# A change to a kernel

A Trainium2 kernel in raw Bass. Each change is traced through the code before it is run; then its result is given, and at the end why.

## The inputs

From the reference program:

~~~python
kernel_name = 'mk_seq_preln_d2_jaxref_r8_bd11f4'
~~~

The reference program's inputs, by name, type and shape:

~~~text
L0_attn_x: float32 [4, 256, 256]
L0_attn_Wqkv: float32 [256, 384]
L0_attn_bqkv: float32 [384]
L0_attn_Wout: float32 [256, 256]
L0_attn_bout: float32 [256]
L0_ffn_gate_w: float32 [32, 256]
L0_ffn_Wg: float32 [32, 256, 96]
L0_ffn_Wu: float32 [32, 256, 96]
L0_ffn_Wd: float32 [32, 96, 256]
L0_ffn_cWg: float32 [16, 256, 128]
L0_ffn_cWu: float32 [16, 256, 128]
L0_ffn_cWd: float32 [16, 128, 256]
L1_attn_w_in: float32 [256, 256]
L1_attn_b_in: float32 [256]
L1_attn_fm_in_w: float32 [1024, 256]
L1_attn_fm_conv_w: float32 [512, 4]
L1_attn_fm_conv_b: float32 [512]
L1_attn_fm_xproj_w: float32 [160, 512]
L1_attn_fm_dt_w: float32 [512, 128]
L1_attn_fm_dt_b: float32 [512]
L1_attn_fm_A_log: float32 [512, 16]
L1_attn_fm_D: float32 [512]
L1_attn_fm_out_w: float32 [256, 512]
L1_attn_bm_in_w: float32 [1024, 256]
L1_attn_bm_conv_w: float32 [512, 4]
L1_attn_bm_conv_b: float32 [512]
L1_attn_bm_xproj_w: float32 [160, 512]
L1_attn_bm_dt_w: float32 [512, 128]
L1_attn_bm_dt_b: float32 [512]
L1_attn_bm_A_log: float32 [512, 16]
L1_attn_bm_D: float32 [512]
L1_attn_bm_out_w: float32 [256, 512]
L1_attn_ln_g: float32 [256]
L1_attn_ln_b: float32 [256]
L1_attn_w_out: float32 [256, 256]
L1_attn_b_out: float32 [256]
L1_ffn_lut: float32 [16]
L1_ffn_gate_idx: int32 [688, 256]
L1_ffn_up_idx: int32 [688, 256]
L1_ffn_down_idx: int32 [256, 688]
~~~

## The kernel

This version passes the check below. Parts that the changes do not touch are left out, as marked.

~~~python
from contextlib import ExitStack
import numpy as np
import concourse.bass as bass
from concourse import mybir
ALU = mybir.AluOpType
ACT = mybir.ActivationFunctionType
AX = mybir.AxisListType
F32 = mybir.dt.float32
F32R = mybir.dt.float32r
U32 = mybir.dt.uint32
I32 = mybir.dt.int32
P = 128
D = 256
KC = D // P
NSEQ, SEQ = 4, 256
T = NSEQ * SEQ
NB = T // P
HALF = 512
NH = T // HALF
EPS = 1e-5
HEADS, GROUPS, HD = 16, 4, 16
# ... lines 22 to 33 left out
DI, DS, DCONV, DTR = 512, 16, 4, 128
DB = DI // P
# ... lines 36 to 38 left out
FI = 688
FB = [(m * P, min(P, FI - m * P)) for m in range((FI + P - 1) // P)]
LUT = 16
LUTW = KC * FI * 2 + len(FB) * D
# ... lines 43 to 45 left out
class Core:
    def __init__(self, nc, ctx):
        self.nc, self.ctx, self.used, self.at, self.size = nc, ctx, [], {}, {}
    def sem(self, name):
        self.used.append(self.nc.alloc_semaphore(name=name))
        return self.used[-1]
# ... lines 52 to 62 left out
    def sb(self, ctx, name, shape, dt=F32):
        made = ctx.enter_context(self.nc.sbuf_tensor(name, shape, dt))
        self.size[made.name] = 4 * int(np.prod(shape[1:]))
        self.at[made.name] = self.nc.sbuf_base - self.size[made.name]
        return made
    def over(self, name, shape, under, dt=F32, skip=0):
        assert skip + np.prod(shape[1:]) * 4 <= self.size[under.name] and self.size[under.name] % 32 == 0
        return self.nc.alloc_sbuf_tensor_at(name, shape, dt, offset=self.at[under.name] + skip)
# ... lines 71 to 74 left out
        return under, self.nc.alloc_sbuf_tensor_at(over, over_shape, F32R, offset=self.nc.sbuf_base - size)
    def ps(self, ctx, name, shape):
        return ctx.enter_context(self.nc.psum_tensor(name, shape, F32))
def seq_view(ap, seg, lo):
    return ap.rearrange("p (b s) -> p b s", s=seg)[:, :, lo:lo + SEQ]
def constants(c, g):
    nc = c.nc
    s_set, s_const = c.sem("s_set"), c.sem("s_const")
    with nc.Block() as block:
        @block.gpsimd
        def _(e):
# ... lines 86 to 92 left out
            e.affine_select(out=g.ident[:, :], in_=g.ident[:, :], compare_op=ALU.not_equal, fill=1.0,
                            base=0, pattern=[[-1, P]], channel_multiplier=1).then_inc(s_const, 1)
            e.affine_select(out=g.gmask[:, :], in_=g.gmask[:, :], compare_op=ALU.is_ge, fill=0.0,
                            base=0, pattern=[[-HD, 8]], channel_multiplier=1).then_inc(s_set, 1)
            e.wait_ge(s_set, 3)
# ... lines 98 to 104 stand in the diff
    s_stat, s_aggr, s_var, s_sd, s_r, s_xn, s_tp, s_ev, s_hi, s_lo = map(
        sem, "stat aggr var sd r xn tp ev hi lo".split())
    with ExitStack() as ctx:
        taken = stats is not None
        stats = stats if taken else c.sb(ctx, name + "_stats", [P, NB, 6])
        mv = c.sb(ctx, name + "_mv", [P, NB, 2])
        sm = c.sb(ctx, name + "_sm", [P, 5, NB])
# ... lines 112 to 118 stand in the diff
                if beside:
                    beside()
            @block.vector
            def _(e):
                for n in range(NB) if not taken else ():
                    if loads:
                        e.wait_ge(loads[n // 2], 16)
                    e.bn_stats(stats[:, n, :], src[:, n, :]).then_inc(s_stat, 1)
# ... lines 127 to 149 left out
                for k in range(KC):
                    if lo is not None:
                        e.wait_ge(s_hi, k + 1)
                        e.tensor_tensor(lo[:, k, :], ps[:, k, :], hi[:, k, :].bitcast(F32),
                                        ALU.subtract).then_inc(s_lo, 1)
            @block.scalar
            def _(e):
                e.wait_ge(s_var, 1)
                e.activation(sd, var, ACT.Sqrt).then_inc(s_sd, 1)
                for k in range(KC):
                    if k in vector_copies:
                        continue
# ... lines 162 to 172 stand in the diff
            @block.tensor
            def _(e):
                for k in range(KC):
                    for n in range(NB):
                        e.wait_ge(s_xn, n + 1)
                        e.transpose(ps[:, k, n * P:(n + 1) * P], xn[:, n, k * P:(k + 1) * P],
                                    g.ident[:, :]).then_inc(s_tp, 1)
def attention(c, g, wt, beside):
    nc = c.nc
    sem = c.sem
    s_q, s_k, s_v, s_qh, s_ql, s_kf, s_kh, s_kl, s_ke, s_kd, s_ve, s_km, s_xb = map(
        sem, [f"at_{n}" for n in "q k v qh ql kf kh kl ke kd ve km xb".split()])
    s_vz, s_bn = c.sem("at_vz"), c.sem("at_bn")
    s_vc, s_pn = c.counters("at_", "vc pn", nc.gpsimd)
    s_sc, s_pt, s_pv, s_op = c.counters("at_", "sc pt pv op", nc.tensor)
    s_mx, s_pe, s_ri, s_x = c.counters("at_", "mx pe ri x", nc.vector)
    s_ex, s_oe, s_qc = c.counters("at_", "ex oe qc", nc.scalar)
    NP = 4
    U = QB * HJ
    SCORES, NORMAL, TURN, VALUES, PROJECT, RESIDUAL = 3, 4, 5, 6, 7, 8
    with ExitStack() as ctx:
# ... lines 194 to 207 left out
                def _(e):
                    beside()
# ... lines 210 to 229 left out
                def _(e):
                    e.tensor_tensor(m2[:, :], g.gmask[:, 0:GROUPS], g.gmask[:, GROUPS:], ALU.add).then_inc(s_km, 1)
                    e.wait_ge(wt.at_in, wt.at_n)
                    e.tensor_tensor(g.x[:, :, :], g.x[:, :, :],
                                    wt.bout[:, :].unsqueeze(1).broadcast_to([P, NB, D]), ALU.add).then_inc(s_xb, 1)
                @block.vector
                def _(e):
                    e.wait_ge(s_k, 1)
                    e.tensor_scalar(kf[:, :], kps[:, :], wt.bk[:, 0:1], 1.0 / HD, ALU.add, ALU.mult).then_inc(s_kf, 1)
                    e.wait_ge(s_kh, 1)
                    e.tensor_tensor(klf[:, :], kf[:, :], khf[:, :].bitcast(F32), ALU.subtract).then_inc(s_kl, 1)
                    e.wait_ge(s_kl, 1)
                    e.wait_ge(s_km, 1)
                    for i in range(GROUPS):
                        e.tensor_scalar(kl[:, i, :], klf[:, :], m2[:, i:i + 1], None, ALU.mult).then_inc(s_kd, 1)
                        e.wait_ge(s_qh, i + 1)
                        e.scalar_tensor_tensor(qs[KV:P, i, :], qps[i % 2][KV:P, :], wt.bq2[KV:P, i:i + 1],
                                               qs[KV:P, i, :].bitcast(F32), ALU.add, ALU.subtract).then_inc(s_ql, 1)
                    e.wait_ge(s_v, 1)
                    e.tensor_tensor(v[:, :, :], vps[:, :, :],
                                    wt.bv[:, :].unsqueeze(1).broadcast_to([P, NB, KV]), ALU.add).then_inc(s_ve, 1)
                @block.scalar
                def _(e):
                    e.wait_ge(s_kf, 1)
                    e.activation(khf[:, :], kf[:, :], ACT.Copy).then_inc(s_kh, 1)
                    e.wait_ge(s_km, 1)
                    for j in range(HJ):
                        e.wait_ge(s_q, j + 1)
                        e.activation(qs[:, j, :], qps[j % 2][:, :], ACT.Identity,
                                     bias=wt.bq2[:, j:j + 1]).then_inc(s_qh, 1)
                        e.wait_ge(s_kh, 1)
                        e.activation(kh[:, j, :], khf[:, :].bitcast(F32), ACT.Copy,
                                     scale=m2[:, j:j + 1]).then_inc(s_ke, 1)
# ... lines 263 to 269 left out
        ri = c.sb(ctx, "ri", [P, U, GROUPS])
# ... lines 271 to 292 left out
        with nc.Block() as block:
# ... lines 294 to 326 left out
                def turn(n, u, s):
                    e.wait_ge(s_pn, START + n + 1)
                    e.wait_ge(s_pe, START + n)
                    for kb in range(QB):
                        for gg in range(GROUPS):
                            mm = e.transpose(tps[:, kb, gg, :], prob[:, u % NP, gg, kb * P:(kb + 1) * P],
                                             g.ident[:, :])
                    mm.then_inc(s_pt, 1)
# ... lines 335 to 369 left out
                def inverse(n, u, s):
                    e.wait_ge(s_ex, START + n + 1)
                    e.reciprocal(ri[:, u, :], rs[:, u, :]).then_inc(s_ri, 1)
# ... lines 373 to 393 left out
            def _(e):
# ... lines 395 to 400 left out
                def exps(n, u, s):
                    e.wait_ge(s_mx, START + n + 1)
                    e.wait_ge(s_pt, START + n - (NP - 1))
                    for gg in range(GROUPS):
                        a = e.activation(prob[:, u % NP, gg, :], sps[:, u % 2, gg, :], ACT.Exp,
                                         bias=mx[:, u, gg:gg + 1],
# ... lines 407 to 421 left out
def routing(c, g, dram, wt, ex):
    nc = c.nc
    ex.lut_in, ex.cw_out = c.sem("ex_lut_in"), c.sem("ex_cw_out")
    s_lg, s_le, s_m8, s_ix, s_if, s_eq, s_mk, s_sh, s_ex, s_me, s_sm, s_rc, s_cw, s_pr, s_tp, s_te = map(
        c.sem, [f"rt_{n}" for n in "lg le m8 ix if eq mk sh ex me sm rc cw pr tp te".split()])
    with ExitStack() as ctx:
# ... lines 428 to 431 left out
        eq = c.sb(ctx, "eq", [P, NB, TOPK, NEXP])
        mask = c.sb(ctx, "mask", [P, NB, NEXP])
# ... lines 434 to 439 stand in the diff
            @block.sync
            def _(e):
                e.dma_start(ex.wr[:, 0, :], dram["moe_w"][0, :, :]).then_inc(ex.s_w[0], 16)
                e.dma_start(ex.lut_i[:, 0:LUTW], dram["lut_idx"]).then_inc(ex.lut_in, 16)
                e.wait_ge(s_te, 1)
                e.dma_start(dram["cw"], ex.cwT[:, :]).then_inc(ex.cw_out, 16)
            @block.tensor
            def _(e):
                e.wait_ge(wt.late_in, wt.late_n)
                for n in range(NB):
                    for k in range(KC):
# ... lines 451 to 456 stand in the diff
                    mm = e.transpose(tps[:, n * P:(n + 1) * P], cw[:, n, :], g.ident[:, :])
                mm.then_inc(s_tp, 1)
            @block.vector
            def _(e):
# ... lines 461 to 482 left out
                e.tensor_tensor(mask[:, :, :], mask[:, :, :], xp[:, :, :], ALU.mult).then_inc(s_me, 1)
                e.wait_ge(s_me, 1)
                e.tensor_reduce(sm[:, 0, :], mask[:, :, :], AX.X, ALU.add).then_inc(s_sm, 1)
# ... lines 486 to 488 left out
                e.tensor_tensor(cw[:, :, 0:NEXP], mask[:, :, :], sm[:, 1, :].unsqueeze(2)
                                .broadcast_to([P, NB, NEXP]), ALU.mult).then_inc(s_cw, 1)
                e.wait_ge(s_cw, 1)
                pair = cw[:, :, 0:NEXP].rearrange("p n (c a) -> p n c a", a=2)
# ... lines 493 to 509 stand in the diff
def expert_buffers(c, ctx):
    ex = Shared()
    ex.s_w = [c.sem(f"ex_w{k}") for k in range(MOE_K)]
    ex.s_z = c.sem("ex_z")
    ex.s_wh, = c.counters("ex_", "wh", c.nc.scalar)
    ex.s_wl, = c.counters("ex_", "wl", c.nc.vector)
    ex.wr = c.sb(ctx, "wr", [P, MOE_K, MOE_WN])
    ex.wh, ex.wl = (c.sb(ctx, n, [P, MOE_K, MOE_WN], F32R) for n in ("wh", "wl"))
    ex.ah, ex.al = (c.sb(ctx, n, [P, 3, T], F32R) for n in ("ah", "al"))
# ... lines 519 to 529 left out
def experts(c, g, dram, xh, xl, ex):
    nc = c.nc
    wr, wh, wl, ah, al, s_w, s_wh, s_wl = ex.wr, ex.wh, ex.wl, ex.ah, ex.al, ex.s_w, ex.s_wh, ex.s_wl
    ZA, ZW, split_high, split_low = ex.ZA, ex.ZW, ex.split_high, ex.split_low
    s_c = [c.sem(f"ex_c{k}") for k in range(MOE_K)]
    s_g, s_u, s_d = c.counters("ex_", "g u d", nc.tensor)
    s_tc, s_a, s_le, s_al = c.counters("ex_", "tc a le al", nc.vector)
    s_si, s_ah = c.counters("ex_", "si ah", nc.scalar)
# ... lines 538 to 540 left out
    with ExitStack() as ctx:
        cwb = c.sb(ctx, "cwb", [P, 3, T])
        si = c.sb(ctx, "si", [P, 3, T])
# ... lines 544 to 574 left out
            def _(e):
                with e.Fori(0, MOE_IT) as j:
                    for k in range(K):
                        n, s = j * K + k, ESLOT[k]
                        e.wait_ge(s_d, START + n)
                        split_high(e, (k + 1) % K, j * 16 + (16 if k < K - 1 else 32))
                        e.wait_ge(s_g, START + n + 1)
                        e.activation(gps[:, :], gps[:, :], ACT.Silu).then_inc(s_si, 1)
                        e.wait_ge(s_d, START + n + 1)
                        e.wait_ge(s_a, START + n + 1)
                        e.activation(ah[:, s, :], ups[:, :], ACT.Copy).then_inc(s_ah, 1)
                e.wait_ge(s_d, START + LAST + 2)
                e.activation(yT[:, 0, :], yps[:, 0, :], ACT.Copy).then_inc(s_ye, 1)
# ... lines 588 to 618 left out
            def _(e):
                with e.Fori(0, MOE_IT) as j:
                    for k in range(K):
                        n, s = j * K + k, ESLOT[k]
                        for q in range(2):
                            e.wait_ge(s_le, START + n * 2 + q + 1)
                            e.wait_ge(s_la, START + n * 2 + q)
                            part = g.lutw[:, k * LCH:(k + 1) * LCH]
                            e.tensor_tensor(part, part, lt[:, q, :], ALU.add).then_inc(s_la, 1)
# ... lines 628 to 666 left out
NSEG = 4
# ... lines 668 to 676 left out
NEVER = 10 ** 6
WPARTS = [slice(i * D, (i + 1) * D) for i in range(2 * DI // D)]
class Side:
    def __init__(self, program):
        self.program, self.due = program, -1
    def advance(self, step):
        while self.due <= step:
            self.due = next(self.program, NEVER)
    def finish(self):
        self.advance(NEVER - 1)
# ... lines 687 to 714 left out
    w.count = 6 * 16
# ... lines 716 to 720 left out
def mamba(c, g, dram, wt, ws, acc, hh, hl, sc):
    nc = c.nc
# ... lines 723 to 729 stand in the diff
    s_rb, s_rc = ([sem(f"row_{n}{i}") for i in range(ROWS)] for n in "bc")
    s_da, s_ub, s_sc, s_hv, s_hp, s_av, s_ap, s_sk, s_g, s_om, s_oa = map(
        sem, "da ub sc hv hp av ap sk g om oa".split())
    xi, sz, dt, u, raw, e1 = sc.xi, sc.sz, sc.dt, sc.u, sc.raw, sc.e1
    RB, RC, uB, hS, hV, hP = sc.RB, sc.RC, sc.uB, sc.hS, sc.hV, sc.hP
    with ExitStack() as ctx:
        ya = [c.ps(ctx, f"ya{i}", [P, HALF]) for i in range(2)]
# ... lines 737 to 742 stand in the diff
        def in_rows(e, k, m, to, done):
            terms = [(wp, x, q) for q in range(KC) for wp, x in ((sc.wh, hh), (sc.wh, hl), (sc.wl, hh))]
            for i, (wp, x, q) in enumerate(terms):
                if i == 3:
                    yield
                mm = e.matmul(to[:, :], wp[:, q, m * P:(m + 1) * P], x[:, q, half_of(k)], start=i == 0,
                              stop=i == len(terms) - 1)
            mm.then_inc(done, 1)
# ... lines 751 to 831 left out
        def out_tensor(e, k, t0):
            w = ws[k // 2]
            e.wait_ge(s_g, DB * (k + 1))
            e.wait_ge(s_u, DB * min(k + 2, NSEG))
            e.wait_ge(s_dtc, DB * min(k + 2, NSEG))
            for m in range(KC):
                if k + m:
                    e.wait_ge(s_oa, KC * k + m)
                for q in range(DB):
                    mm = e.matmul(S2[:, :], w.out[:, q, m * P:(m + 1) * P], sz[:, k % 2, q, :], start=q == 0,
                                  stop=q == DB - 1)
# ... lines 843 to 852 stand in the diff
            yield from project_tensor(e, k)
            yield 26
            if k == 1:
                yield from gate_tensor(e, k, [26, 28, 30, 32])
            else:
                yield from out_tensor(e, k - 2, 26)
# ... lines 859 to 1021 left out
        def split_vector(e):
            for i, p in enumerate(WPARTS):
                yield 59 + 2 * i
                e.wait_ge(s_wp, i + 1)
                e.wait_ge(s_wh, len(WPARTS) + i + 1)
                e.tensor_tensor(sc.wl[:, :, p], S0[:, :].rearrange("p (k n) -> p k n", k=KC),
                                sc.wh[:, :, p].bitcast(F32), ALU.subtract).then_inc(s_wl, 1)
        def out_vector(e, k, t0):
# ... lines 1030 to 1036 stand in the diff
            e.tensor_tensor(DTB[d][:, :], DTB[d][:, :], u[:, k % 2, d, :], ALU.add).then_inc(s_dt, 1)
            e.wait_ge(s_dt, DB * k + d + 1)
            e.tensor_tensor(u[:, k % 2, d, :], DTB[d][:, :], xi[:, k % 2, d, :], ALU.mult).then_inc(s_u, 1)
# ... lines 1040 to 1055 left out
        with nc.Block() as block:
            @block.sync
            def _(e):
# ... lines 1059 to 1061 left out
                for i in range(rows + BEHIND):
# ... lines 1063 to 1069 left out
                    if r >= 0:
                        if r >= ROWS:
                            e.wait_ge(s_hv, vector_steps(2 * (r - ROWS) + 2))
                            e.wait_ge(s_hp, pool_steps(2 * (r - ROWS) + 2))
# ... lines 1074 to 1079 stand in the diff
                e.wait_ge(ws[0].ready, ws[0].count)
                for m in range(DB):
                    for t in range(DCONV):
                        e.tensor_scalar(sc.dg[:, m, t, :], g.ident[:, :], ws[0].cvw[:, m, t:t + 1], None,
                                        ALU.mult).then_inc(s_dg, 1)
                for w in ws:
                    e.wait_ge(w.ready, w.count)
                    for d in range(DB):
                        e.tensor_scalar(w.dD[:, d, :], g.ident[:, :], w.Dv[:, d:d + 1], None,
                                        ALU.mult).then_inc(s_dd, 1)
# ... lines 1090 to 1113 left out
            def _(e):
                for h in range(NH):
                    for m in range(KC):
                        e.wait_ge(s_in, KC * h + m + 1)
                        hs = half_of(h)
                        e.activation(acc[:, m, hs], INB[h][m][:, :], ACT.Gelu,
                                     bias=wt.b_in[:, m:m + 1]).then_inc(s_h, 1)
# ... lines 1121 to 1162 left out
                def low(k):
                    for i, p in enumerate(WPARTS):
                        e.wait_ge(s_wh, i + 1)
                        e.tensor_tensor(sc.wl[:, :, p], sc.win[:, :, p], sc.wh[:, :, p].bitcast(F32),
                                        ALU.subtract).then_inc(s_wl, 1)
# ... lines 1168 to 1220 left out
            def _(e):
                def add(n, at, done):
                    return e.matmul(ya[n % 2][:, :], g.ident[:, :], at, start=False, stop=False,
                                    skip_group_check=True).then_inc(done, 1)
# ... lines 1225 to 1237 left out
                for pair in range(STEPS // PSTEP):
# ... lines 1239 to 1243 left out
                    for i, n in enumerate(summed(pair)):
# ... lines 1245 to 1251 left out
                        if on_pool(n):
                            k = pool_steps(n)
                            e.wait_ge(s_hp, k + 1)
                            add(n, hP[:, k % PBUF, :], s_ap)
                        else:
                            k = vector_steps(n)
                            e.wait_ge(s_hv, k + 1)
                            add(n, hV[:, k % CBUF, :], s_av)
# ... lines 1260 to 1399 stand in the diff
    pass
def build(nc, dram, out):
    with ExitStack() as ctx:
        c = Core(nc, ctx)
        g = Shared()
        g.x = c.sb(ctx, "x", [P, NB, D])
        g.feat = c.sb(ctx, "feat", [P, KC, T])
        g.lutw = c.sb(ctx, "lutw", [P, MOE_K * LCH])
        g.ident = c.sb(ctx, "ident", [P, P])
# ... lines 1409 to 1414 left out
        wt = Shared()
        chunks = lambda name: dram[name].rearrange("(k p) n -> p k n", p=P)
        wt.gate, wt.w_in, wt.w_out = (c.sb(ctx, n, [P, KC, w]) for n, w in
                                      (("gate", NEXP), ("w_in", D), ("w_out", D)))
        wt.b_in, wt.b_out = c.sb(ctx, "b_in", [P, KC]), c.sb(ctx, "b_out", [P, D])
        wt.ln = c.sb(ctx, "ln_gb", [P, 2, KC])
        s_x = [c.kept(f"x_in{q}") for q in range(NB // 2)]
        g.stats = c.sb(ctx, "x_stats", [P, NB, 6])
        wt.at_in, wt.late_in = c.kept("at_in"), c.kept("late_in")
        at = ctx.enter_context(ExitStack())
        wt.wq2, wt.wk2, wt.wv = (c.sb(at, n, [P, KC, w]) for n, w in (
            ("wq2", HJ * P), ("wk2", P), ("wv", KV)))
        wt.wout = c.sb(at, "wout", [P, HJ, D])
        wt.bq2, wt.bk, wt.bv, wt.bout = (c.sb(at, n, [P, w]) for n, w in (
            ("bq2", HJ), ("bk", 1), ("bv", KV), ("bout", D)))
# ... lines 1430 to 1458 left out
        with ExitStack() as moe:
            g.lut_f = c.sb(moe, "lut_f", [P, MOE_K * LCH])
            xh = c.sb(moe, "xh", [P, KC, T], F32R)
            xl = c.sb(moe, "xl", [P, KC, T], F32R)
            layernorm(c, g, "ln2", g.x, g.feat, hi=xh, lo=xl, stats=g.stats)
            ex = expert_buffers(c, moe)
            ex.lut_i = g.lut_f.bitcast(I32)
# ... lines 1466 to 1473 stand in the diff
                w.cvw, w.cvb = c.sb(mm, dr + "_cvw", [P, DB, DCONV]), c.sb(mm, dr + "_cvb", [P, DB])
                w.dtb = c.sb(mm, dr + "_dtb", [P, DB])
                w.out, w.dD = c.sb(mm, dr + "_w_o", [P, DB, D]), c.sb(mm, dr + "_dD", [P, DB, P])
            sc.wh = c.sb(mm, "wh_in", [P, KC, 2 * DI], F32R)
            sc.win, sc.wl = c.sb_twice(mm, "win", [P, KC, 2 * DI], "wl_in", [P, KC, 2 * DI])
# ... lines 1479 to 1481 left out
            sc.xi, sc.sz, sc.dt, sc.u = (c.sb(mm, n, [P, 2, DB, HALF]) for n in ("xi", "sz", "dt", "u"))
# ... lines 1483 to 1487 left out
            sc.bcr = c.over("bcr", [2 * DS, HALF], g.feat, skip=12 * HALF)
# ... lines 1489 to 1491 left out
                dt_weights(nc.sync, dram, "fm", sc)
            layernorm(c, g, "ln3", g.x, g.feat, xn=c.over("ln3_xn", [P, NB, D], sc.u), beside=first_weights)
# ... lines 1494 to 1508 stand in the diff
    from concourse.bass_utils import run_bass_kernel_spmd
    f = {k: np.asarray(v) for k, v in inputs.items()}
    def columns(v):
        return v.reshape(-1, P).T
    def by_hidden(gate, up, down, count):
        rows = count * P
        flat = [w.transpose(1, 0, 2).reshape(KC, P, count, P).transpose(2, 1, 0, 3).reshape(count, P, KC * P)
# ... lines 1516 to 1528 left out
    down = np.zeros((len(FB) * P, D), f["L1_ffn_down_idx"].dtype)
    down[:FI] = f["L1_ffn_down_idx"].T
    down = down.reshape(len(FB), P, D).transpose(1, 0, 2).reshape(P, len(FB) * D)
# ... lines 1532 to 1558 left out
~~~

## The check

Each version is built for the chip and then run in the instruction-level simulator with its race detector on. The run must end, and the outputs must be finite and agree with the reference within bounds. A version can fail by a data race, a semaphore race, a deadlock, NaN or inf, wrong values, a read of memory that it has not written, or a refusal by the build. The simulator fills memory that was never written with NaN and refuses most reads of bytes that still belong to an earlier tile. The race detector takes semaphore waits and drains, with what follows from them, as order. Queue order serves between TensorE's matmuls and transposes, except in the row-tile case below; on another engine it does not order a compute instruction's write after an earlier compute instruction's read, whatever the distance. It also counts as data races, when nothing orders them, two engines on one PSUM bank and 32-partition quadrant, reads included; two matmuls from different row tiles of one tiling mode into one bank and quadrant; and two Pool instructions in which different Q7 cores both read or both write the same 16 partitions, the cores being counted from each operand's start partition. A wait on an engine's compute instruction covers its earlier compute instructions. Most reads of SBUF or PSUM bytes last written under another tensor's name are refused, padding included.

## Change 1, to the kernel above

~~~diff
--- before.py
+++ after.py
@@ -98,7 +98,7 @@
             e.affine_select(out=g.gmask[:, :], in_=g.gmask[:, :], compare_op=ALU.is_ge, fill=0.0,
                             base=HD - 1, pattern=[[HD, 8]], channel_multiplier=-1).then_inc(s_const, 1)
             e.wait_ge(s_const, 4)
-def layernorm(c, g, name, src, feat=None, gamma=None, beta=None, hi=None, lo=None, loads=None, stats=None,
+def layernorm(c, g, name, src, feat=None, hi=None, lo=None, loads=None, stats=None,
               beside=None, xn=None):
     nc = c.nc
     sem = lambda n: c.sem(f"{name}_{n}")
@@ -112,7 +112,7 @@
         xn = c.sb(ctx, name + "_xn", [P, NB, D]) if xn is None else xn
         ps = c.ps(ctx, name + "_ps", [P, KC, T])
         var, sd, r, q = (sm[:, i, :] for i in range(4))
-        vector_copies = [1] if gamma is None and hi is None else []
+        vector_copies = [1] if hi is None else []
         with nc.Block() as block:
             @block.sync
             def _(e):
@@ -162,11 +162,8 @@
                     e.wait_ge(s_tp, NB * (k + 1))
                     if hi is not None:
                         e.activation(hi[:, k, :], ps[:, k, :], ACT.Copy).then_inc(s_hi, 1)
-                    elif gamma is None:
+                    else:
                         e.activation(feat[:, k, :], ps[:, k, :], ACT.Copy).then_inc(s_ev, 1)
-                    else:
-                        e.activation(feat[:, k, :], ps[:, k, :], ACT.Identity, bias=beta[:, k:k + 1],
-                                     scale=gamma[:, k:k + 1]).then_inc(s_ev, 1)
                 for k in range(KC) if hi is not None and feat is not None else ():
                     e.wait_ge(s_lo, k + 1)
                     e.activation(feat[:, k, :], ps[:, k, :], ACT.Copy).then_inc(s_ev, 1)
@@ -434,6 +431,9 @@
         xp = c.sb(ctx, "xp", [P, NB, NEXP])
         sm = c.sb(ctx, "rsm", [P, 2, NB])
         cw = c.sb(ctx, "cw", [P, NB, NCW])
+        gw, mean, off = c.sb(ctx, "gw", [P, KC, D]), c.sb(ctx, "mean", [P, P]), c.sb(ctx, "off", [P, KC, P])
+        wps = c.ps(ctx, "wps", [P, 2, D])
+        s_1d, s_gw, s_of, s_wp, s_wo = map(c.sem, [f"rt_{n}" for n in "1d gw of wp wo".split()])
         lps = c.ps(ctx, "lps", [P, NB, NEXP])
         tps = c.ps(ctx, "ctps", [NCW, T])
         with nc.Block() as block:
@@ -451,6 +451,14 @@
                         mm = e.matmul(lps[:, n, :], g.feat[:, k, n * P:(n + 1) * P], wt.gate[:, k, :],
                                       start=k == 0, stop=k == KC - 1)
                 mm.then_inc(s_lg, 1)
+                e.wait_ge(s_gw, KC)
+                e.wait_ge(s_1d, 1)
+                for k in range(KC):
+                    e.matmul(wps[:, 0, :], mean[:, :], gw[:, k, :], start=k == 0, stop=k == KC - 1)
+                e.wait_ge(s_of, KC)
+                for k in range(KC):
+                    mm = e.matmul(wps[:, 1, :], off[:, k, :], wt.w_out[:, k, :], start=k == 0, stop=k == KC - 1)
+                mm.then_inc(s_wp, 1)
                 e.wait_ge(s_cw, 1)
                 e.wait_ge(s_pr, 2)
                 for n in range(NB):
@@ -493,17 +501,29 @@
                 e.tensor_tensor(cw[:, :, NEXP:NCW], pair[:, :, :, 0], pair[:, :, :, 1], ALU.add).then_inc(s_pr, 1)
                 e.wait_ge(s_pr, 1)
                 e.tensor_scalar(cw[:, :, NEXP:NCW], cw[:, :, NEXP:NCW], SMALL, None, ALU.mult).then_inc(s_pr, 1)
+                e.wait_ge(s_wp, 1)
+                e.tensor_tensor(wt.w_out[:, :, :], gw[:, :, :], wps[:, 0:1, :].broadcast_to([P, KC, D]),
+                                ALU.subtract).then_inc(s_wo, 1)
+                e.scalar_tensor_tensor(wt.b_out[:, :], wps[:, 1, :], float(D), wt.b_out[:, :], ALU.mult,
+                                       ALU.add).then_inc(s_wo, 1)
                 e.wait_ge(s_tp, 1)
                 e.tensor_copy(ex.cwT[:, :], tps[:, :]).then_inc(s_te, 1)
                 ex.split_low(e, 0, 1)
             @block.gpsimd
             def _(e):
+                e.memset(mean[:, :], 1.0 / D).then_inc(s_1d, 1)
                 for zero in (ex.ah[:, ex.ZA, :], ex.al[:, ex.ZA, :], ex.wh[:, ex.ZW, :], ex.wl[:, ex.ZW, :]):
                     e.memset(zero.bitcast(F32), 0.0).then_inc(ex.s_z, 1)
                 e.memset(g.lutw[:, :], 0.0).then_inc(ex.s_z, 1)
                 e.memset(g.lut_f[:, LUTW:], 0.0).then_inc(ex.s_z, 1)
             @block.scalar
             def _(e):
+                e.wait_ge(wt.late_in, wt.late_n)
+                for k in range(KC):
+                    e.activation(gw[:, k, :], wt.w_out[:, k, :], ACT.Identity, scale=wt.ln[:, 0, k:k + 1]).then_inc(s_gw, 1)
+                e.wait_ge(s_1d, 1)
+                for k in range(KC):
+                    e.activation(off[:, k, :], mean[:, :], ACT.Identity, scale=wt.ln[:, 1, k:k + 1]).then_inc(s_of, 1)
                 ex.split_high(e, 0, 16)
                 e.wait_ge(s_sh, 1)
                 e.activation(xp[:, :, :], xp[:, :, :], ACT.Exp).then_inc(s_ex, 1)
@@ -723,7 +743,7 @@
     sem = lambda n: c.sem("mb_" + n)
     by_seq = lambda ap: ap.rearrange("p (b s) -> p b s", s=SEQ)
     s_in, s_h, s_hh, s_hl, s_wp, s_wh, s_wl = map(sem, "in h hh hl wp wh wl".split())
-    s_pad, s_A, s_dd, s_dg = map(sem, "pad A dd dg".split())
+    s_pad, s_A, s_dd, s_dg, s_res = map(sem, "pad A dd dg res".split())
     s_x, s_raw, s_c, s_cv, s_z, s_zc, s_xi, s_sz = map(sem, "x raw c cv z zc xi sz".split())
     s_xb, s_bcc, s_bc, s_xl, s_lr, s_dm, s_ab, s_e1, s_ln, s_mx, s_dt, s_dtc, s_u = map(
         sem, "xb bcc bc xl lr dm ab e1 ln mx dt dtc u".split())
@@ -737,6 +757,7 @@
         da = [c.ps(ctx, f"da{i}", [P, HALF]) for i in range(DABUF)]
         S0, S1, S2 = (c.ps(ctx, f"side{i}", [P, HALF]) for i in range(3))
         DTB = [S2, S0, S1, S2]
+        LB = [S2, S0]
         INB = [[S0, S1], [S2, da[0]]]
         half_of = lambda seg: slice(seg % 2 * HALF, (seg % 2 + 1) * HALF)
         GZ = [[ya[0], ya[1], da[1], da[2]], [S0, S2, S0, S2], [S0, S1, S0, S1], [S0, S1, S0, S1]]
@@ -843,10 +864,30 @@
                     if q == DB - 1:
                         mm.then_inc(s_om, 1)
                     yield t0 + DB * m + q + 1
+        def last_out_tensor(e):
+            k = NSEG - 1
+            w = ws[k // 2]
+            yield 46
+            e.wait_ge(s_g, DB * k + 2)
+            e.wait_ge(s_oa, KC * k)
+            for m in range(KC):
+                for q in range(2):
+                    e.matmul(LB[m][:, :], w.out[:, q, m * P:(m + 1) * P], sz[:, k % 2, q, :], start=q == 0, stop=False,
+                             skip_group_check=True)
+                    yield 47 + 2 * m + q
+            yield NEVER - 1
+            for q in range(2, DB):
+                e.wait_ge(s_g, DB * k + q + 1)
+                for m in range(KC):
+                    mm = e.matmul(LB[m][:, :], w.out[:, q, m * P:(m + 1) * P], sz[:, k % 2, q, :], start=False,
+                                  stop=q == DB - 1, skip_group_check=True)
+                    if q == DB - 1:
+                        mm.then_inc(s_om, 1)
         def side_tensor(e, seg):
             if seg == NSEG - 1:
                 yield 26
                 yield from out_tensor(e, seg - 1, 26)
+                yield from last_out_tensor(e)
                 return
             k = seg + 1
             yield 2
@@ -1030,7 +1071,8 @@
             for m in range(KC):
                 yield t0 + DB * m
                 e.wait_ge(s_om, KC * k + m + 1)
-                e.tensor_tensor(acc[:, m, half_of(k)], S2[:, :], acc[:, m, half_of(k)], ALU.add).then_inc(s_oa, 1)
+                from_bank = LB[m] if k == NSEG - 1 else S2
+                e.tensor_tensor(acc[:, m, half_of(k)], from_bank[:, :], acc[:, m, half_of(k)], ALU.add).then_inc(s_oa, 1)
         def softplus(e, k, d):
             e.wait_ge(s_ln, DB * k + d + 1)
             e.wait_ge(s_mx, DB * k + d + 1)
@@ -1074,6 +1116,8 @@
                         e.dma_start(RC[:, r % ROWS, :], row(r, DS)).then_inc(s_rc[r % ROWS], 16)
             @block.gpsimd
             def _(e):
+                e.tensor_tensor(g.x[:, :, :], g.x[:, :, :], wt.b_out[:, :].unsqueeze(1).broadcast_to([P, NB, D]),
+                                ALU.add).then_inc(s_res, 1)
                 e.memset(raw[:, :, :, 0:PADC], 0.0).then_inc(s_pad, 1)
                 e.memset(raw[:, :, :, PADC + SEQ:], 0.0).then_inc(s_pad, 1)
                 e.memset(sc.zero[:, :], 0.0).then_inc(s_pad, 1)
@@ -1260,140 +1304,236 @@
                         side.advance(pair % 2 * PSTEP + i)
                     if pair % 2:
                         side.finish()
-                Side(out_tensor(e, NSEG - 1, 0)).finish()
-def to_tokens(c, g, name, feat, tok):
+def finish(c, g, out, wt, acc):
     nc = c.nc
-    s_t, s_e = c.sem(name + "_t"), c.sem(name + "_e")
+    sem = lambda n: c.sem("fo_" + n)
+    s_t, s_z, s_bs, s_ag, s_va, s_ln, s_r, s_nw, s_x, s_xn, s_tp, s_hi, s_lo = map(
+        sem, "t z bs ag va ln r nw x xn tp hi lo".split())
+    s_lh, s_ll, s_g, s_u, s_si, s_a, s_ah, s_al, s_y, s_xo, s_o = map(
+        sem, "lh ll g u si a ah al y xo o".split())
+    M, HB = len(FB), NB // NH
+    tables = [(h, m) for h in range(NH) for m in range(M)]
+    parts = [slice(0, KC * FI), slice(KC * FI, 2 * KC * FI), slice(2 * KC * FI, LUTW)]
+    def views(w):
+        return (w[:, parts[0]].rearrange("p (k n) -> p k n", k=KC), w[:, parts[1]].rearrange("p (k n) -> p k n", k=KC),
+                w[:, parts[2]].rearrange("p (m n) -> p m n", m=M))
     with ExitStack() as ctx:
-        ps = c.ps(ctx, name + "_ps", [P, NB, D])
+        lh, ll = (c.sb(ctx, n, [P, LUTW], F32R) for n in ("lut_h", "lut_l"))
+        (gh, uh, dh), (gl, ul, dl) = views(lh), views(ll)
+        xh, xl = (c.sb(ctx, n, [P, KC, T], F32R) for n in ("ff_xh", "ff_xl"))
+        xn = c.sb(ctx, "ff_xn", [P, NB, D])
+        st, mv = c.sb(ctx, "fo_st", [P, 2, NB, 6]), c.sb(ctx, "fo_mv", [P, 2, NB, 2])
+        va, ri, qq = (c.sb(ctx, n, [P, 2, NB]) for n in ("fo_va", "fo_ri", "fo_qq"))
+        si, a = c.sb(ctx, "ff_si", [P, 2, HALF]), c.sb(ctx, "ff_a", [P, 2, HALF])
+        ah, al = (c.sb(ctx, n, [P, M, T], F32R) for n in ("ff_ah", "ff_al"))
+        pt = [c.ps(ctx, f"fo_t{h}", [P, HB, D]) for h in range(NH)]
+        pz = [c.ps(ctx, f"fo_z{h}", [P, HB, D]) for h in range(NH)]
+        flat = lambda ap: ap[:, :, :].rearrange("p n d -> p (n d)")
+        turned = [flat(p).rearrange("p (k t) -> p k t", k=KC) for p in pt]
+        gate_up = [[flat(p)[:, i * HALF:(i + 1) * HALF] for i in range(2)] for p in (pz[0], pt[0])]
+        down = [pz[1], pt[1]]
+        blocks = lambda h: slice(h * HB, (h + 1) * HB)
+        half_of = lambda h: slice(h * HALF, (h + 1) * HALF)
         with nc.Block() as block:
             @block.tensor
             def _(e):
-                for n in range(NB):
+                def turn(h):
                     for k in range(KC):
-                        mm = e.transpose(ps[:, n, k * P:(k + 1) * P], feat[:, k, n * P:(n + 1) * P], g.ident[:, :])
+                        for n in range(HB):
+                            e.wait_ge(s_xn, h * HB + n + 1)
+                            mm = e.transpose(turned[h][:, k, n * P:(n + 1) * P], xn[:, h * HB + n, k * P:(k + 1) * P],
+                                             g.ident[:, :])
+                        mm.then_inc(s_tp, 1)
+                def gates(i):
+                    h, m = tables[i]
+                    o, r = FB[m]
+                    if m == 0:
+                        e.wait_ge(s_lo, KC * (h + 1))
+                    if i >= 2:
+                        e.wait_ge(s_a, i - 1)
+                    for j, (wh, wl, sem) in enumerate(((gh, gl, s_g), (uh, ul, s_u))):
+                        terms = [(w, x, k) for w, x in ((wh, xh), (wh, xl), (wl, xh)) for k in range(KC)]
+                        for t, (w, x, k) in enumerate(terms):
+                            if i == 0 and t == 2 * KC:
+                                e.wait_ge(s_ll, j + 1)
+                            mm = e.matmul(gate_up[i % 2][j][0:r, :], w[:, k, o:o + r], x[:, k, half_of(h)],
+                                          start=t == 0, stop=t == len(terms) - 1)
+                        mm.then_inc(sem, 1)
+                def down_half(h):
+                    if h == 0:
+                        e.wait_ge(s_x, NB)
+                        e.wait_ge(s_ll, len(parts))
+                    for odd in range(2):
+                        for some in (range(M - 1), range(M - 1, M)):
+                            for n in range(odd, HB, 2):
+                                for m in some:
+                                    if n == 0:
+                                        e.wait_ge(s_al, h * M + m + 1)
+                                    r = FB[m][1]
+                                    at = slice((h * HB + n) * P, (h * HB + n + 1) * P)
+                                    for i, (x, w) in enumerate(((ah, dh), (ah, dl), (al, dh))):
+                                        mm = e.matmul(down[h][:, n, :], x[0:r, m, at], w[0:r, m, :],
+                                                      start=m + i == 0, stop=m == M - 1 and i == 2)
+                                if odd and m == M - 1:
+                                    mm.then_inc(s_y, 1)
+                for h in range(NH):
+                    for n in range(HB):
+                        at = slice((h * HB + n) * P, (h * HB + n + 1) * P)
+                        for k in range(KC):
+                            mm = e.transpose(pt[h][:, n, k * P:(k + 1) * P], acc[:, k, at], g.ident[:, :])
                     mm.then_inc(s_t, 1)
+                    for n in range(HB):
+                        at = slice((h * HB + n) * P, (h * HB + n + 1) * P)
+                        for k in range(KC):
+                            mm = e.matmul(pz[h][:, n, :], acc[:, k, at], wt.w_out[:, k, :], start=k == 0, stop=k == KC - 1)
+                    mm.then_inc(s_z, 1)
+                turn(0)
+                for i in range(len(tables)):
+                    gates(i)
+                    if i == 3:
+                        turn(1)
+                    if i == M + 1:
+                        down_half(0)
+                down_half(1)
+            @block.vector
+            def _(e):
+                def variance(l, h, count, done):
+                    e.wait_ge(s_bs, count)
+                    for n in range(h * HB, (h + 1) * HB):
+                        e.bn_aggr(mv[:, l, n, :], st[:, l, n, :]).then_inc(s_ag, 1)
+                    e.wait_ge(s_ag, done * HB)
+                    e.tensor_scalar(va[:, l, blocks(h)], mv[:, l, blocks(h), 1], EPS, None, ALU.add).then_inc(s_va, 1)
+                def inverse(l, h, count):
+                    v, r, q = (x[:, l, blocks(h)] for x in (va, ri, qq))
+                    e.wait_ge(s_r, count)
+                    e.tensor_tensor(q, r, r, ALU.mult).then_inc(s_nw, 1)
+                    e.wait_ge(s_nw, 4 * count - 3)
+                    e.tensor_tensor(q, q, v, ALU.mult).then_inc(s_nw, 1)
+                    e.wait_ge(s_nw, 4 * count - 2)
+                    e.tensor_scalar(q, q, -0.5, 1.5, ALU.mult, ALU.add).then_inc(s_nw, 1)
+                    e.wait_ge(s_nw, 4 * count - 1)
+                    e.tensor_tensor(r, r, q, ALU.mult).then_inc(s_nw, 1)
+                    e.wait_ge(s_nw, 4 * count)
+                def sums_stats(h):
+                    e.wait_ge(s_t, h + 1)
+                    for n in range(HB):
+                        e.bn_stats(st[:, 0, h * HB + n, :], pt[h][:, n, :]).then_inc(s_bs, 1)
+                def output(h):
+                    e.wait_ge(s_z, h + 1)
+                    for n in range(HB):
+                        b = h * HB + n
+                        e.scalar_tensor_tensor(g.x[:, b, :], pz[h][:, n, :], ri[:, 0, b:b + 1], g.x[:, b, :],
+                                               ALU.mult, ALU.add).then_inc(s_x, 1)
+                        e.wait_ge(s_x, b + 1)
+                        e.bn_stats(st[:, 1, b, :], g.x[:, b, :]).then_inc(s_bs, 1)
+                def normal(h):
+                    for b in range(h * HB, (h + 1) * HB):
+                        e.tensor_scalar(xn[:, b, :], g.x[:, b, :], mv[:, 1, b, 0:1], ri[:, 1, b:b + 1],
+                                        ALU.subtract, ALU.mult).then_inc(s_xn, 1)
+                def low_x(h):
+                    for k in range(KC):
+                        e.wait_ge(s_hi, h * KC + k + 1)
+                        e.tensor_tensor(xl[:, k, half_of(h)], turned[h][:, k, :], xh[:, k, half_of(h)].bitcast(F32),
+                                        ALU.subtract).then_inc(s_lo, 1)
+                def act(i):
+                    r = FB[tables[i][1]][1]
+                    e.wait_ge(s_si, i + 1)
+                    e.wait_ge(s_u, i + 1)
+                    if i >= 2:
+                        e.wait_ge(s_al, i - 1)
+                    e.tensor_tensor(a[0:r, i % 2, :], gate_up[i % 2][1][0:r, :], si[0:r, i % 2, :],
+                                    ALU.mult).then_inc(s_a, 1)
+                def low(i):
+                    h, m = tables[i]
+                    r = FB[m][1]
+                    e.wait_ge(s_ah, i + 1)
+                    e.tensor_tensor(al[0:r, m, half_of(h)], a[0:r, i % 2, :], ah[0:r, m, half_of(h)].bitcast(F32),
+                                    ALU.subtract).then_inc(s_al, 1)
+                def result(h):
+                    for n in range(HB):
+                        b = h * HB + n
+                        e.wait_ge(s_y, b // 2 + 1)
+                        e.tensor_tensor(g.x[:, b, :], down[h][:, n, :], g.x[:, b, :], ALU.add).then_inc(s_xo, 1)
+                sums_stats(0)
+                variance(0, 0, HB, 1)
+                sums_stats(1)
+                inverse(0, 0, 1)
+                output(0)
+                variance(1, 0, 3 * HB, 2)
+                variance(0, 1, 3 * HB, 3)
+                inverse(1, 0, 2)
+                normal(0)
+                inverse(0, 1, 3)
+                low_x(0)
+                output(1)
+                variance(1, 1, 4 * HB, 4)
+                act(0)
+                act(1)
+                low(0)
+                inverse(1, 1, 4)
+                normal(1)
+                for i in range(2, len(tables)):
+                    act(i)
+                    low(i - 1)
+                    if i == 3:
+                        low_x(1)
+                    if i == M + 3:
+                        result(0)
+                low(len(tables) - 1)
+                result(1)
             @block.scalar
             def _(e):
-                for q in range(2):
-                    e.wait_ge(s_t, 4 * (q + 1))
-                    e.activation(tok[:, 4 * q:4 * q + 4, :], ps[:, 4 * q:4 * q + 4, :], ACT.Copy).then_inc(s_e, 1)
-def mamba_output(c, g, wt, lh, ll):
-    nc = c.nc
-    s_mm, s_b, s_x, s_bn, s_lh, s_ll = map(c.sem, [f"mo_{n}" for n in "mm b x bn lh ll".split()])
-    parts = [slice(q * LUTW // 4, (q + 1) * LUTW // 4) for q in range(4)]
-    w, b = wt.w_out, wt.b_out
-    with ExitStack() as ctx:
-        ps = c.ps(ctx, "mo_ps", [P, NB, D])
-        with nc.Block() as block:
-            @block.tensor
-            def _(e):
-                for n in range(NB):
+                def table_high(i):
+                    e.activation(lh[:, parts[i]], g.lutw[:, parts[i]], ACT.Copy).then_inc(s_lh, 1)
+                def inverse(l, h, count):
+                    v, r = va[:, l, blocks(h)], ri[:, l, blocks(h)]
+                    e.wait_ge(s_va, count)
+                    e.activation(r, v, ACT.Ln).then_inc(s_ln, 1)
+                    e.wait_ge(s_ln, count)
+                    e.activation(r, r, ACT.Exp, scale=-0.5).then_inc(s_r, 1)
+                def high_x(h):
                     for k in range(KC):
-                        mm = e.matmul(ps[:, n, :], g.feat[:, k, n * P:(n + 1) * P], w[:, k, :],
-                                      start=k == 0, stop=k == KC - 1)
-                    if n % 2:
-                        mm.then_inc(s_mm, 1)
+                        e.wait_ge(s_tp, h * KC + k + 1)
+                        e.activation(xh[:, k, half_of(h)], turned[h][:, k, :], ACT.Copy).then_inc(s_hi, 1)
+                def silu(i):
+                    r = FB[tables[i][1]][1]
+                    e.wait_ge(s_g, i + 1)
+                    if i >= 2:
+                        e.wait_ge(s_a, i - 1)
+                    e.activation(si[0:r, i % 2, :], gate_up[i % 2][0][0:r, :], ACT.Silu).then_inc(s_si, 1)
+                def high(i):
+                    h, m = tables[i]
+                    r = FB[m][1]
+                    e.wait_ge(s_a, i + 1)
+                    e.activation(ah[0:r, m, half_of(h)], a[0:r, i % 2, :], ACT.Copy).then_inc(s_ah, 1)
+                e.preload_act_table_set("natural_log_exp_and_others")
+                table_high(0)
+                inverse(0, 0, 1)
+                table_high(1)
+                inverse(1, 0, 2)
+                inverse(0, 1, 3)
+                high_x(0)
+                table_high(2)
+                silu(0)
+                silu(1)
+                high(0)
+                e.preload_act_table_set("natural_log_exp_and_others")
+                inverse(1, 1, 4)
+                for i in range(2, len(tables)):
+                    silu(i)
+                    high(i - 1)
+                    if i == 3:
+                        high_x(1)
+                high(len(tables) - 1)
             @block.gpsimd
-            def _(e):
-                e.tensor_tensor(g.x[:, :, :], g.x[:, :, :], b[:, :].unsqueeze(1).broadcast_to([P, NB, D]),
-                                ALU.add).then_inc(s_b, 1)
-            @block.scalar
-            def _(e):
-                for p in parts:
-                    e.activation(lh[:, p], g.lutw[:, p], ACT.Copy).then_inc(s_lh, 1)
-            @block.vector
             def _(e):
                 for i, p in enumerate(parts):
                     e.wait_ge(s_lh, i + 1)
                     e.tensor_tensor(ll[:, p], g.lutw[:, p], lh[:, p].bitcast(F32), ALU.subtract).then_inc(s_ll, 1)
-                e.wait_ge(s_b, 1)
+            @block.sync
+            def _(e):
                 for n in range(NB):
-                    e.wait_ge(s_mm, n // 2 + 1)
-                    e.tensor_tensor(g.x[:, n, :], ps[:, n, :], g.x[:, n, :], ALU.add).then_inc(s_x, 1)
-                    e.wait_ge(s_x, n + 1)
-                    e.bn_stats(g.stats[:, n, :], g.x[:, n, :]).then_inc(s_bn, 1)
-def table_ffn(c, g, out, lh, ll, xh, xl):
-    nc = c.nc
-    s_g, s_u, s_si, s_a, s_ah, s_al, s_y, s_x, s_o = map(c.sem, [f"ff_{n}" for n in "g u si a ah al y x o".split()])
-    M = len(FB)
-    def views(w):
-        return (w[:, 0:KC * FI].rearrange("p (k n) -> p k n", k=KC),
-                w[:, KC * FI:2 * KC * FI].rearrange("p (k n) -> p k n", k=KC),
-                w[:, 2 * KC * FI:LUTW].rearrange("p (m n) -> p m n", m=M))
-    (gh, uh, dh), (gl, ul, dl) = views(lh), views(ll)
-    with ExitStack() as ctx:
-        si = c.sb(ctx, "ff_si", [P, 2, T])
-        a = c.sb(ctx, "ff_a", [P, 2, T])
-        ah = c.sb(ctx, "ff_ah", [P, M, T], F32R)
-        al = c.sb(ctx, "ff_al", [P, M, T], F32R)
-        ps = [c.ps(ctx, f"ff_p{i}", [P, T]) for i in range(4)]
-        def low(e, m):
-            r = FB[m][1]
-            e.wait_ge(s_ah, m + 1)
-            e.tensor_tensor(al[0:r, m, :], a[0:r, m % 2, :], ah[0:r, m, :].bitcast(F32),
-                            ALU.subtract).then_inc(s_al, 1)
-        with nc.Block() as block:
-            @block.tensor
-            def _(e):
-                for m, (o, r) in enumerate(FB):
-                    for wh, wl, b, sem in ((gh, gl, 2 * (m % 2), s_g), (uh, ul, 2 * (m % 2) + 1, s_u)):
-                        if m >= 2:
-                            e.wait_ge(s_a, m - 1)
-                        for h in range(NH):
-                            terms = [(w, x, k) for k in range(KC) for w, x in ((wh, xh), (wh, xl), (wl, xh))]
-                            for i, (w, x, k) in enumerate(terms):
-                                mm = e.matmul(ps[b][0:r, h * HALF:(h + 1) * HALF], w[:, k, o:o + r],
-                                              x[:, k, h * HALF:(h + 1) * HALF], start=i == 0, stop=i == len(terms) - 1)
-                        mm.then_inc(sem, 1)
-                e.wait_ge(s_a, M - 1)
-                for odd in range(2):
-                    for some in (range(M - 1), range(M - 1, M)):
-                        for n in range(odd, NB, 2):
-                            for m in some:
-                                if n == 0:
-                                    e.wait_ge(s_al, m + 1)
-                                r = FB[m][1]
-                                for i, (x, w) in enumerate(((ah, dh), (ah, dl), (al, dh))):
-                                    mm = e.matmul(ps[n // 4][:, (n % 4) * D:(n % 4 + 1) * D],
-                                                  x[0:r, m, n * P:(n + 1) * P], w[0:r, m, :],
-                                                  start=m + i == 0, stop=m == M - 1 and i == 2)
-                            if odd and m == M - 1:
-                                mm.then_inc(s_y, 1)
-            @block.scalar
-            def _(e):
-                def high(m):
-                    r = FB[m][1]
-                    e.wait_ge(s_a, m + 1)
-                    e.activation(ah[0:r, m, :], a[0:r, m % 2, :], ACT.Copy).then_inc(s_ah, 1)
-                for m, (o, r) in enumerate(FB):
-                    e.wait_ge(s_g, m + 1)
-                    if m >= 2:
-                        e.wait_ge(s_a, m - 1)
-                    e.activation(si[0:r, m % 2, :], ps[2 * (m % 2)][0:r, :], ACT.Silu).then_inc(s_si, 1)
-                    if m:
-                        high(m - 1)
-                high(M - 1)
-            @block.vector
-            def _(e):
-                for m, (o, r) in enumerate(FB):
-                    e.wait_ge(s_si, m + 1)
-                    e.wait_ge(s_u, m + 1)
-                    if m >= 2:
-                        e.wait_ge(s_al, m - 1)
-                    e.tensor_tensor(a[0:r, m % 2, :], ps[2 * (m % 2) + 1][0:r, :], si[0:r, m % 2, :],
-                                    ALU.mult).then_inc(s_a, 1)
-                    if m:
-                        low(e, m - 1)
-                low(e, M - 1)
-                for n in range(NB):
-                    e.wait_ge(s_y, n // 2 + 1)
-                    e.tensor_tensor(g.x[:, n, :], ps[n // 4][:, (n % 4) * D:(n % 4 + 1) * D], g.x[:, n, :],
-                                    ALU.add).then_inc(s_x, 1)
-            @block.sync
-            def _(e):
-                for n in range(NB):
-                    e.wait_ge(s_x, n + 1)
+                    e.wait_ge(s_xo, n + 1)
                     e.dma_start(out[n * P:(n + 1) * P, :], g.x[:, n, :]).then_inc(s_o, 16)
                 e.wait_ge(s_o, NB * 16)
 class Shared:
@@ -1466,8 +1606,8 @@
             routing(c, g, dram, wt, ex)
             experts(c, g, dram, xh, xl, ex)
         c.recycle()
+        acc = c.sb(ctx, "acc", [P, KC, T])
         with ExitStack() as mm:
-            acc = c.sb(mm, "acc", [P, KC, T])
             wf, wb, sc = Shared(), Shared(), Shared()
             for w, dr in ((wf, "fm"), (wb, "bm")):
                 w.A, w.Dv = c.sb(mm, dr + "_A", [P, DB, DS]), c.sb(mm, dr + "_Dv", [P, DB])
@@ -1494,15 +1634,7 @@
             with ExitStack() as banks:
                 hh, hl = (c.sb(banks, n, [P, KC, T], F32R) for n in ("hh", "hl"))
                 mamba(c, g, dram, wt, [wf, wb], acc, hh, hl, sc)
-            rt = c.over("r_tok", [P, NB, D], sc.xi)
-            to_tokens(c, g, "rt_tok", acc, rt)
-            layernorm(c, g, "lnm", rt, g.feat, gamma=wt.ln[:, 0, :], beta=wt.ln[:, 1, :])
-        with ExitStack() as ffn:
-            lh, ll = (c.sb(ffn, n, [P, LUTW], F32R) for n in ("lut_h", "lut_l"))
-            xh, xl = (c.sb(ffn, n, [P, KC, T], F32R) for n in ("ff_xh", "ff_xl"))
-            mamba_output(c, g, wt, lh, ll)
-            layernorm(c, g, "ln4", g.x, hi=xh, lo=xl, stats=g.stats)
-            table_ffn(c, g, out, lh, ll, xh, xl)
+        finish(c, g, out, wt, acc)
 def kernel(**inputs):
     import numpy as np
     import concourse.bacc as bacc
~~~

### Trace

1. Hunks in order.
 - `layernorm` loses `gamma`/`beta`; `vector_copies` depends on `hi` alone.
 - `routing` gains `gw`, `mean`, `off` (SBUF), `wps` (2 KiB of PSUM) and five semaphores, and rewrites `wt.w_out` and `wt.b_out`.
 - `mamba` gains `s_res`, `LB = [S2, S0]`, `last_out_tensor`, a bank choice in `out_vector` and a Pool add into `g.x`; the trailing `out_tensor` call goes.
 - `finish` replaces `to_tokens`, `lnm`, `mamba_output`, `ln4` and `table_ffn`, with `pt` and `pz` filling PSUM.
 - `build` moves `acc` to `ctx`.

2. `layernorm`. Both calls that used `gamma` or relied on `ln4` are removed. The remaining printed calls pass `hi`/`lo` or neither, and the `else` branch is the old `gamma is None` branch. Closed.

3. Routing arithmetic. `gw` is w_out scaled per row by gamma. `mean` holds 1/256, so `wps[:, 0]` is the column mean of `gw` on every partition. `w_out = gw - mean` gives x·w_out = (x − mean(x))·gw. `off` is beta/256, so `wps[:, 1]` times `float(D)` is beta·W, added to `b_out`. The algebra equals the old norm followed by projection, with the 1/sd left for later.

4. Routing order. Does the vector write of `w_out` overtake its readers? ACT reads it and raises `s_gw` to 2; PE waits 2, reads it for `off`, then raises `s_wp`; DVE waits `s_wp`. ACT and PE both wait `late_in`. Two groups share the `wps` bank: the first has finished before the second's start clears the bits, and the Trainium skill (PSUM) says that clearing leaves data. DVE reads only after both. Each DVE instruction has one PSUM input. `mean` is set first on Pool, so `s_1d` depends on nothing. PE's later transposes go to `ctps`, other banks. Closed.

5. Mamba Pool add. `g.x += b_out` precedes the pad memsets. Its visible readers are in `finish`, a later block. `s_res` has no waiter, as the old `to_tokens` `s_e` had none while the next block read `tok`; the block end carries the order. No printed mamba line touches `g.x`.

6. `last_out_tensor`, k = 3. At step 46 it waits `s_g` ≥ 14 and `s_oa` ≥ 6, then writes S2 and S0 for q = 0, 1. S2's last reader is `out_vector` k = 2, which `s_oa` 6 covers. Is S0 free? It is DTB[1], and the preceding `out_tensor(2)` waited `s_u` 16 and `s_dtc` 16. Other S0 readers for z are in omitted lines. Could PE starve at 46? By then it has issued the whole even pair, which is where d = 0 and 1 lie if steps run d by d; the gate's issuing lines are left out. `yield NEVER - 1` resumes in `finish()`, because `advance(NEVER - 1)` accepts it; then `s_g` 15 and 16 admit q = 2, 3. That is the same point as the removed trailing call, after the last pair. `s_om` reaches 7 for S2 and then 8 for S0, while DVE reads S2 at 7 and S0 at 8. Different banks; closed as far as printed.

7. `finish` space. lut_h/lut_l 34,304 B, xh/xl 16,384, xn 8,192, si and a 8,192, ah/al 49,152, about 1 KiB of statistics. The removed code held 34,304 + 16,384 + 49,152 + 16,384 in one stage, so growth is nil apart from `acc` at 8,192. PSUM is 4 × 4 KiB = 8 banks exactly.

8. `finish`, first part. PE: pt[0], `s_t` 1; pz[0], `s_z` 1; pt[1], `s_t` 2; pz[1], `s_z` 2. DVE `sums_stats(0)` reads pt[0] while PE is in pz[0]. Counts: `s_bs` 4, 8 after `sums_stats(1)`, 12 after `output(0)`, 16 after `output(1)`; the waits are 4, 12, 12, 16. `s_ag` waits are 4, 8, 12, 16. `s_va` goes 1 (0,0), 2 (1,0), 3 (0,1), 4 (1,1), and ACT's `inverse` calls use the same order. Newton waits for count 2 are 5, 6, 7, 8. Each DVE read of its own result is behind such a wait, which the skill's VectorE page requires.

9. Does `turn(0)` overwrite pt[0] under DVE? It waits `s_xn` ≥ 1, and `normal(0)` follows `sums_stats(0)` on DVE, so the wait covers the read. For k = 0, ACT reads bank 0 at `s_tp` 1 while PE writes bank 1; DVE reads bank 0 after `s_hi` 1. `gates(0)` needs `s_lo` 2 and writes pz[0], last read in `output(0)`, earlier on DVE. `gates(1)` writes pt[0] after `low_x(0)`. Meanwhile `output(1)` reads pz[1]. Disjoint.

10. Tables. `s_lo` 2 implies `s_hi`, and ACT issued `table_high(0)` and `table_high(1)` before `high_x(0)`, so gh and uh are ready. At t = 4 of table 0 PE waits `s_ll` 1, then 2, before gl and ul. `down_half(0)` waits `s_ll` 3, which implies `s_lh` 3. Pool's operands there are all SBUF.

11. Middle trips, M = 6. `gates(2)` waits `s_a` 1, which follows `silu(0)` and the up read. Deadlock around `turn(1)`? It needs `normal(1)`, which needs `s_r` 4; ACT gives that after `high(0)`, which needs `s_a` 1 from `act(0)`, already issued. `high_x(1)` on ACT follows `high(2)`, needing `act(2)`; DVE's `low_x(1)` follows `low(2)`, needing `high(2)`. PE has `turn(1)` straight after `gates(3)`. No cycle. `gates(6)` needs `s_lo` 4, given at i = 3.

12. `down_half(0)` follows `gates(7)` and needs `s_al` 6, given by `low(5)` at DVE's i = 6, which needs only `gates(6)`. DVE's `result(0)` is at i = 9, after `gates(9)` and so after the half. pz[1] is free by `s_x` 8. Even n finish before odd n start in a bank, so no open group is cleared. `s_y` 1 comes when bank 0 is complete and only n = 3 in bank 1 remains, so the DVE read has no PE neighbour.

13. Last trip. `down_half(1)` uses pt[1], whose readers ended before `s_lo` 4. It waits `s_al` 7 to 12. `result` writes `g.x` after its own earlier reads: `s_y` follows PE's `s_xn` waits, which cover `normal`'s reads. Buffers `a` and `si` are guarded by `s_al` i−1 and `s_a` i−1. Last rows are 0:48 in both writers and readers of al, ah, a and si. Output DMAs follow `s_xo` n + 1 and the end waits 128.

14. Forecast. No fault met. The riskiest new access is the early write of S0 and S2 in mamba's last segment, closed for S2 by `e.wait_ge(s_oa, KC * k)` and for S0's DTB reads by the `s_u`/`s_dtc` waits of `out_tensor(2)`; the omitted z reads and gate issue points keep some doubt. A pass is expected.

Verdict before the run: it passes the check (chance of passing: 80 in 100).

### Result

The version passed the check. It also gave the right result on a Trainium2 chip.

## Why change 1 passed

A near version failed with a data race:

~~~text
PsumBankConflict: PSUM bank conflict (core 0): DVE READ(fo_t1) and the earlier PE WRITE(fo_t1) both use PSUM bank 2, partitions 0-31, and nothing orders them: the earlier instruction is PE instruction #3195 and engine DVE is only synchronized with PE instructions through #3177.
Prior Instruction I-8354 :  PE Matmult out=[dt.float32@fo_t1_set+256:[[1024, 128], [1, 256]]] in=[dt.float32r@lut_h_set+3776:[[4288, 128], [1, 256]], dt.float32r@ff_al_set+4736:[[6144, 128], [1, 128]]] start_tensor_calc=False stop_tensor_calc=False tile_size=(128, 128) tile_position=(0, 0) 
[cut]
~~~

From that version to this one:

~~~diff
--- before.py
+++ after.py
@@ -1375,5 +1375,5 @@
                                         mm = e.matmul(down[h][:, n, :], x[0:r, m, at], w[0:r, m, :],
                                                       start=m + i == 0, stop=m == M - 1 and i == 2)
-                                if m == M - 1:
+                                if odd and m == M - 1:
                                     mm.then_inc(s_y, 1)
                 for h in range(NH):
@@ -1451,7 +1451,7 @@
                                     ALU.subtract).then_inc(s_al, 1)
                 def result(h):
-                    for j, n in enumerate((0, 2, 1, 3)):
+                    for n in range(HB):
                         b = h * HB + n
-                        e.wait_ge(s_y, h * HB + j + 1)
+                        e.wait_ge(s_y, b // 2 + 1)
                         e.tensor_tensor(g.x[:, b, :], down[h][:, n, :], g.x[:, b, :], ALU.add).then_inc(s_xo, 1)
                 sums_stats(0)
@@ -1533,7 +1533,6 @@
             @block.sync
             def _(e):
-                for i in range(NB):
-                    n = i // HB * HB + (0, 2, 1, 3)[i % HB]
-                    e.wait_ge(s_xo, i + 1)
+                for n in range(NB):
+                    e.wait_ge(s_xo, n + 1)
                     e.dma_start(out[n * P:(n + 1) * P, :], g.x[:, n, :]).then_inc(s_o, 16)
                 e.wait_ge(s_o, NB * 16)
~~~

The easiest place to break is the hand-over of `down[h]` from PE to DVE. Each 2 KiB bank holds two blocks, n = 0, 1 and n = 2, 3, but PE computes the even blocks first. A count raised after n = 0 therefore arrives while the same bank still has n = 1 to come.

The near version did that: `if m == M - 1:` raised `s_y` for every block, and `result` read in the order 0, 2, 1, 3. The message shows it in `fo_t1`, which is `down[1]`. The PE write at offset 256 is n = 1; offsets 3776 (2752 + 4·256) and 4736 (4·1024 + 640) give m = 4. DVE was synchronized through #3177. Three matmuls of n = 2 and fifteen of n = 1 lead to #3195, so #3177 is the last matmul of n = 0 and the read is likely that of n = 0.

Here `if odd and m == M - 1:` raises `s_y` only after n = 1 and n = 3, and `e.wait_ge(s_y, b // 2 + 1)` opens a bank when both its blocks are complete. The counts run 1 to 4.

The deciding rule, that two engines may not use one bank and quadrant unordered, is in the message and on the Trainium skill's PSUM page, which calls it a hardware error. This version also gave the right result on the chip.

The trace in hindsight. Step 12 states the order for `down[0]`: "`s_y` 1 comes when bank 0 is complete and only n = 3 in bank 1 remains"; the same for `down[1]`, at `s_y` 3, is exactly what the near version lacked.

Step 7 is false at "growth is nil apart from `acc`". The five groups plus 704 B of statistics make 116,928 B, against 116,224 B removed, so growth is 704 B besides the 8,192 B of `acc`. The pass shows that it fits.

Step 6 rested on left-out lines for the z readers of S0 and the gate's issue points, and step 5 on the block end ordering the Pool add. The pass settles both for the checker. The other counts recomputed agree with the code.

To carry over. When PE fills two blocks of one PSUM bank and quadrant out of order, without waiting for the read in between, and another engine reads them, check that the count the reader waits for is raised after the last write to the whole bank, not after the block it reads.
